# A change to a kernel

A Trainium2 kernel in Tile for eight cores. Each change is traced through the code before it is run; then its result is given, and at the end why.

## The inputs

From the reference program:

~~~python
kernel_name = 'mk_seq_postln_d1_jaxref_r4_8a79c0'
~~~

The reference program's inputs, by name, type and shape, before any split over the cores:

~~~text
L0_attn_hidden_states: bfloat16 [8, 1024, 256]
L0_attn_w_in: bfloat16 [1024, 256]
L0_attn_w_conv: bfloat16 [512, 1, 4]
L0_attn_w_xproj: bfloat16 [96, 512]
L0_attn_w_dt: bfloat16 [512, 64]
L0_attn_b_dt: bfloat16 [512]
L0_attn_A_log: bfloat16 [512, 16]
L0_attn_D: bfloat16 [512]
L0_attn_w_out: bfloat16 [256, 512]
L0_ffn_W_qkv: bfloat16 [256, 768]
L0_ffn_b_qkv: bfloat16 [768]
L0_ffn_W_gate: bfloat16 [256, 8]
L0_ffn_b_gate: bfloat16 [8]
L0_ffn_W_experts: bfloat16 [8, 256, 256]
L0_ffn_b_experts: bfloat16 [8, 256]
~~~

## The kernel

This version passes the check below.

~~~python
from contextlib import ExitStack
from concourse import mybir
AL = mybir.AluOpType
AF = mybir.ActivationFunctionType
AX = mybir.AxisListType
BF = mybir.dt.bfloat16
F32 = mybir.dt.float32
ET = mybir.EngineType
L = 1024
T = 128
NT = L // T
NS = 16
SAFE = 70.0
EPS = 1e-5
def input_shard_spec():
    return {"L0_attn_hidden_states": (("core_a", "core_b", "hbm"), None, None)}
class Threads:
    def __init__(self):
        self.slot = 0
        self.live = []
    def add(self, gen, prio):
        self.live.append([prio, self.slot, gen])
        self.live.sort(key=lambda t: t[0])
    def run(self, budget):
        for t in list(self.live):
            while budget > 0 and t[1] <= self.slot:
                try:
                    wait, cost = next(t[2])
                except StopIteration:
                    self.live.remove(t)
                    break
                t[1] = self.slot + wait
                budget -= cost
        self.slot += 1
def kernel(tc, ins, outs):
    with tc.manual_schedule(engines={ET.PE, ET.Activation, ET.DVE, ET.Pool}):
        body(tc, ins, outs)
def body(tc, ins, outs):
    nc = tc.nc
    out = outs[0]
    V, S, G, PE = nc.vector, nc.scalar, nc.gpsimd, nc.tensor
    x_in = ins["L0_attn_hidden_states"]
    w_in, w_conv = ins["L0_attn_w_in"], ins["L0_attn_w_conv"]
    w_xproj, w_dt, b_dt = ins["L0_attn_w_xproj"], ins["L0_attn_w_dt"], ins["L0_attn_b_dt"]
    A_log, Dp, w_out = ins["L0_attn_A_log"], ins["L0_attn_D"], ins["L0_attn_w_out"]
    W_qkv, b_qkv = ins["L0_ffn_W_qkv"], ins["L0_ffn_b_qkv"]
    W_gate, b_gate = ins["L0_ffn_W_gate"], ins["L0_ffn_b_gate"]
    W_e, b_e = ins["L0_ffn_W_experts"], ins["L0_ffn_b_experts"]
    combd = nc.dram_tensor("combd", [NT, 8 * T], BF)
    cdram = nc.dram_tensor("cdram", [NT, NS * T], BF)
    with ExitStack() as st:
        P1 = st.enter_context(tc.sbuf_pool(name="persist", bufs=1))
        W2 = st.enter_context(tc.sbuf_pool(name="work", bufs=2))
        stm = st.enter_context(ExitStack())
        WM = stm.enter_context(tc.sbuf_pool(name="mamba", bufs=2, side="right"))
        st0 = st.enter_context(ExitStack())
        P0 = st0.enter_context(tc.sbuf_pool(name="startup", bufs=1))
        psA = st.enter_context(tc.psum_pool(name="psA", bufs=2))
        psB = st.enter_context(tc.psum_pool(name="psB", bufs=2))
        psC = st.enter_context(tc.psum_pool(name="psC", bufs=1))
        def big(name="big"):
            return psA.tile([128, 1024], F32, tag="big", name=name)
        def dbxt(name="dbx"):
            return psB.tile([128, 512], F32, tag="dbx", name=name)
        def yt(name="y"):
            return psC.tile([128, 512], F32, tag="y", name=name)
        def pvt(name="pv"):
            return psC.tile([128, 512], F32, tag="pv", name=name)
        wcb = P0.tile([128, 4, 4], BF, name="wcb")
        nc.sync.dma_start(out=wcb[:], in_=w_conv[:, :, :].rearrange("(b p) o k -> p b (o k)", p=128))
        wi = P0.tile([128, 8, 256], BF, name="wi")
        wiv = w_in[:, :].rearrange("(b p) h -> p b h", p=128)
        nc.scalar.dma_start(out=wi[:, 0:4], in_=wiv[:, 0:4])
        xs = P1.tile([128, 8, 256], BF, name="xs")
        xv = x_in[0].rearrange("(b p) h -> p b h", p=128)
        nc.sync.dma_start(out=xs[:, 0:2], in_=xv[:, 0:2])
        alog = P0.tile([128, 4, 16], BF, name="alog")
        nc.scalar.dma_start(out=alog[:], in_=A_log[:, :].rearrange("(b p) n -> p b n", p=128))
        wx = P0.tile([96, 512], BF, name="wx")
        nc.sync.dma_start(out=wx[0:64, :], in_=w_xproj[0:64, :])
        nc.sync.dma_start(out=wx[64:80, :], in_=w_xproj[80:96, :])
        nc.sync.dma_start(out=wx[80:96, :], in_=w_xproj[64:80, :])
        wdt = P0.tile([128, 4, 64], BF, name="wdt")
        nc.sync.dma_start(out=wdt[:], in_=w_dt[:, :].rearrange("(b p) r -> p b r", p=128))
        bdtb = P0.tile([128, 4], BF, name="bdtb")
        db = P0.tile([128, 4], BF, name="db")
        with nc.allow_non_contiguous_dma(reason="small vectors"):
            nc.sync.dma_start(out=bdtb[:], in_=b_dt[:].rearrange("(b p) -> p b", p=128))
            nc.sync.dma_start(out=db[:], in_=Dp[:].rearrange("(b p) -> p b", p=128))
        nc.sync.dma_start(out=xs[:, 2:8], in_=xv[:, 2:8])
        nc.sync.dma_start(out=wi[:, 4:8], in_=wiv[:, 4:8])
        wo = P0.tile([128, 2, 512], BF, name="wo")
        nc.sync.dma_start(out=wo[:], in_=w_out[:, :].rearrange("(b p) d -> p b d", p=128))
        wq = P0.tile([128, 2, 512], BF, name="wq")
        nc.sync.dma_start(out=wq[:], in_=W_qkv[:, 0:512].rearrange("(b p) d -> p b d", p=128))
        wvg = P1.tile([128, 2, 264], BF, name="wvg")
        bvg = P1.tile([1, 264], BF, name="bvg")
        bqk = P0.tile([128, 8], BF, name="bqk")
        ident = P1.tile([128, 128], BF, name="ident")
        V.memset(ident[:], 1.0)
        G.affine_select(out=ident[:], in_=ident[:], pattern=[[-1, 128]], compare_op=AL.is_equal,
                        fill=0.0, base=0, channel_multiplier=1)
        wqk = P1.tile([128, 2, 2, NS, 32], BF, name="wqk")
        V.memset(wqk[:].rearrange("p a b c d -> p (a b c d)").bitcast(F32), 0.0)
        for _ in range(7):
            warm = yt("warm")
            PE.matmul(out=warm[:], lhsT=wqk[:, 0, 0, 0:4, :].rearrange("p a b -> p (a b)"),
                      rhs=wqk[:, 0].rearrange("p a b c -> p (a b c)")[:, 0:512], start=True, stop=True)
        xT = P0.tile([128, 2, L + 4], BF, name="xT")
        V.memset(xT[:, :, 0:3], 0.0)
        V.memset(bqk[:], 0.0)
        neghalf = P1.tile([128, 2], F32, name="neghalf")
        V.memset(neghalf[:], -0.5)
        ones1 = P1.tile([1, 128], BF, name="ones1")
        V.memset(ones1[:], 1.0)
        nc.sync.dma_start(out=wvg[:, :, 0:256], in_=W_qkv[:, 512:768].rearrange("(b p) d -> p b d", p=128))
        bq4 = b_qkv[0:512].rearrange("(qk g s i) -> s i qk g", qk=2, g=4, s=4)
        with nc.allow_non_contiguous_dma(reason="small"):
            nc.sync.dma_start(out=wvg[:, :, 256:264], in_=W_gate[:, :].rearrange("(b p) d -> p b d", p=128))
            for s in range(4):
                for q_ in range(2):
                    nc.sync.dma_start(out=bqk[32 * s:32 * s + 16, 4 * q_:4 * q_ + 4], in_=bq4[s, :, q_, :])
        nc.sync.dma_start(out=bvg[:, 0:256], in_=b_qkv[512:768].unsqueeze(0))
        nc.sync.dma_start(out=bvg[:, 256:264], in_=b_gate[:].unsqueeze(0))
        Apos = P1.tile([128, 4, 16], F32, name="Apos")
        S.activation(out=Apos[:], in_=alog[:], func=AF.Exp)
        Ad = WM.tile([128, 4, NS, 128], BF, name="Ad", bufs=1)
        def make_Ad(b):
            G.affine_select(out=Ad[:, b], in_=Apos[:, b, :].unsqueeze(2).to_broadcast([128, NS, 128]),
                            pattern=[[0, NS], [-1, 128]], compare_op=AL.is_equal, fill=0.0, base=0, channel_multiplier=1)
        make_Ad(0)
        dconv = P0.tile([128, 4, 4, 128], BF, name="dconv")
        for b in range(4):
            V.tensor_tensor(out=dconv[:, b], in0=ident[:].unsqueeze(1).to_broadcast([128, 4, 128]),
                            in1=wcb[:, b, :].unsqueeze(2).to_broadcast([128, 4, 128]), op=AL.mult)
        vaug = P1.tile([128, 8, NS, 32], BF, name="vaug")
        def load_xT(b0, nb):
            ps = big("xTp")
            for hb in range(2):
                for i in range(nb):
                    PE.matmul(out=ps[:, hb * 512 + i * 128: hb * 512 + (i + 1) * 128],
                              lhsT=xs[:, b0 + i, hb * 128:(hb + 1) * 128], rhs=ident[:], start=True, stop=True)
            S.copy(out=xT[:, :, 3 + b0 * 128: 3 + (b0 + nb) * 128],
                   in_=ps[:].rearrange("p (h t) -> p h t", h=2)[:, :, 0:nb * 128])
        load_xT(0, 2)
        wf = P0.tile([128, 4, 2, 4, 128], BF, name="wf")
        for b in range(4):
            ps = big("wfp")
            for hb in range(2):
                PE.matmul(out=ps[:, hb * 512:(hb + 1) * 512], lhsT=wi[:, b, hb * 128:(hb + 1) * 128],
                          rhs=dconv[:, b].rearrange("p k d -> p (k d)"), start=True, stop=True)
            o = wf[:, b].rearrange("p h k d -> p (h k d)")
            if b % 2 == 0:
                V.tensor_scalar(out=o, in0=ps[:], scalar1=0.5, scalar2=None, op0=AL.mult)
            else:
                S.activation(out=o, in_=ps[:], func=AF.Copy, scale=0.5)
        wxT = P1.tile([128, 4, 96], BF, name="wxT")
        ps = dbxt("wxp")
        for b in range(4):
            PE.matmul(out=ps[:, b * 96:(b + 1) * 96], lhsT=wx[:, b * 128:(b + 1) * 128], rhs=ident[0:96, 0:96],
                      start=True, stop=True)
        V.tensor_copy(out=wxT[:].rearrange("p b c -> p (b c)"), in_=ps[:, 0:384])
        wdT = P1.tile([64, 512], BF, name="wdT")
        ps = dbxt("wdp")
        for b in range(4):
            PE.matmul(out=ps[0:64, b * 128:(b + 1) * 128], lhsT=wdt[:, b, :], rhs=ident[:], start=True, stop=True)
        S.copy(out=wdT[:], in_=ps[0:64, 0:512])
        bdt = P1.tile([128, 4], F32, name="bdt")
        dd = P1.tile([128, 4], F32, name="dd")
        ddiag = P1.tile([128, 4, 128], BF, name="ddiag")
        wr = P0.tile([128, 2, 512], BF, name="wr")
        hs = P1.tile([128, 4, L], BF, name="hs")
        gt = P1.tile([128, 4, L], BF, name="gt")
        delta = P1.tile([128, 4, L], BF, name="delta")
        dtT = P1.tile([80, L], BF, name="dtT")
        Btok = P1.tile([128, NT, NS], F32, name="Btok")
        def silu_a(ps, n):
            th = P0.tile([128, 512], F32, tag="th", name="th", bufs=2)
            S.activation(out=th[:, 0:n], in_=ps, func=AF.Tanh)
            return th
        def silu_b(o, th, ps, n):
            V.scalar_tensor_tensor(out=o, in0=th[:, 0:n], scalar=1.0, in1=ps, op0=AL.add, op1=AL.mult)
        def hs_mm(ps, b, t0, n, lo, hi):
            kh = [(k, hb) for k in range(4) for hb in range(2)]
            for i in range(lo, hi):
                k, hb = kh[i]
                PE.matmul(out=ps[:, 0:n], lhsT=wf[:, b, hb, k, :], rhs=xT[:, hb, t0 + k: t0 + k + n],
                          start=(i == 0), stop=(i == 7))
        def g_mm(ps, b, t0, n):
            for hb in range(2):
                PE.matmul(out=ps[:, 0:n], lhsT=wr[:, hb, b * 128:(b + 1) * 128],
                          rhs=xT[:, hb, t0 + 3: t0 + 3 + n], start=(hb == 0), stop=(hb == 1))
        def pre_x(t0, n):
            ps = big("xdbl")
            for b in range(4):
                PE.matmul(out=ps[0:80, 0:n], lhsT=wxT[:, b, 0:80], rhs=hs[:, b, t0:t0 + n], start=(b == 0), stop=(b == 3))
            nb = n // 128
            for i in range(nb):
                tb = t0 // 128 + i
                for b in range(4):
                    PE.matmul(out=ps[:, 512 + i * NS: 512 + (i + 1) * NS], lhsT=hs[:, b, tb * 128:(tb + 1) * 128],
                              rhs=wxT[:, b, 80:96], start=(b == 0), stop=(b == 3))
            S.copy(out=dtT[:, t0:t0 + n], in_=ps[0:80, 0:n])
            V.tensor_copy(out=Btok[:, t0 // 128:t0 // 128 + nb, :],
                          in_=ps[:, 512:512 + nb * NS].rearrange("p (b n) -> p b n", n=NS))
            for c in range(t0 // T, (t0 + n) // T):
                nc.sync.dma_start(out=cdram[c].rearrange("(n t) -> n t", n=NS), in_=dtT[64:80, c * T:(c + 1) * T])
        def pre_d(t0, n, b0):
            ps = big("dtp")
            for i in range(2):
                PE.matmul(out=ps[:, i * 512: i * 512 + n], lhsT=wdT[:, (b0 + i) * 128:(b0 + i + 1) * 128],
                          rhs=dtT[0:64, t0:t0 + n], start=True, stop=True)
            for i in range(2):
                S.activation(out=delta[:, b0 + i, t0:t0 + n], in_=ps[:, i * 512: i * 512 + n], func=AF.Softplus,
                             bias=bdt[:, b0 + i:b0 + i + 1])
        def pre_gen(t0, n, gparts):
            load_xT(t0 // 128, n // 128)
            yield 1, 400
            pend = None
            for b in range(4):
                ps = pvt("inp")
                hs_mm(ps, b, t0, n, 0, 3)
                if pend:
                    pend()
                yield 0, 480
                hs_mm(ps, b, t0, n, 3, 6)
                yield 0, 480
                hs_mm(ps, b, t0, n, 6, 8)
                th = silu_a(ps[:, 0:n], n)
                yield 1, 400
                gs = []
                for t1, m in gparts:
                    pg = big("rsp")
                    g_mm(pg, b, t1, m)
                    tg = silu_a(pg[:, 0:m], m)
                    if not gs:
                        silu_b(hs[:, b, t0:t0 + n], th, ps[:, 0:n], n)
                    gs.append(1)
                    if len(gparts) > 1 and len(gs) == 1:
                        yield 1, 400
                        silu_b(gt[:, b, t1:t1 + m], tg, pg[:, 0:m], m)
                    else:
                        def pend(b=b, t1=t1, m=m, tg=tg, pg=pg):
                            silu_b(gt[:, b, t1:t1 + m], tg, pg[:, 0:m], m)
                yield 1, 400
            pend()
            pre_x(t0, n)
            yield 2, 700
            pre_d(t0, n, 0)
            yield 1, 400
            pre_d(t0, n, 2)
            pre_done.update(range(t0 // T, (t0 + n) // T))
            yield 1, 400
        zl = P1.tile([128, 4, NS], F32, name="zl")
        x1 = P1.tile([128, 8, 256], BF, name="x1")
        x1T = P1.tile([128, 2, L], BF, name="x1T")
        qk = P1.tile([128, 8, L], BF, name="qk")
        lg = P1.tile([128, 8, 8], F32, name="lg")
        comb = P1.tile([128, 8, 8], F32, name="comb")
        combb = P1.tile([128, 8, 8], BF, name="combb")
        woT = P1.tile([128, 4, 256], BF, name="woT")
        bqf = P1.tile([128, 8], F32, name="bqf")
        nm = P1.tile([128, 32], F32, name="nm")
        blkf = P1.tile([128, 4], F32, name="blkf")
        blk = P1.tile([128, 4], BF, name="blk")
        flag = P1.tile([1, 1], mybir.dt.int32, name="flag")
        def defer(n, fn):
            def gen():
                yield n, 0
                fn()
            g_ = gen()
            next(g_)
            th_.live.append([-1, th_.slot + n, g_])
            th_.live.sort(key=lambda t: t[0])
        chunk = {}
        pre_done = {0, 1}
        chunk_ready = set()
        def mprep_gen(j):
            t0 = j * T
            while j not in pre_done:
                yield 1, 0
            cb = WM.tile([128, NS, T], BF, tag="cb", name="cb")
            nc.sync.dma_start(out=cb[:].rearrange("p n t -> p (n t)"),
                              in_=cdram[j].unsqueeze(0).to_broadcast([128, NS * T]))
            Bd = WM.tile([128, NS, 128], BF, tag="Bd", name="Bd")
            G.affine_select(out=Bd[:], in_=Btok[:, j, :].unsqueeze(2).to_broadcast([128, NS, 128]),
                            pattern=[[0, NS], [-1, 128]], compare_op=AL.is_equal, fill=0.0, base=0, channel_multiplier=1)
            u = WM.tile([128, 4, T], BF, tag="u", name="u", bufs=1)
            V.tensor_tensor(out=u[:], in0=delta[:, :, t0:t0 + T], in1=hs[:, :, t0:t0 + T], op=AL.mult)
            uT = WM.tile([128, 512], BF, tag="uT", name="uT")
            chunk[j] = (cb, Bd, uT)
            yield 1, 0
            ps = big("uTp")
            for b in range(4):
                PE.matmul(out=ps[:, b * 128:(b + 1) * 128], lhsT=u[:, b, :], rhs=ident[:], start=True, stop=True)
            S.copy(out=uT[:], in_=ps[:, 0:512])
            chunk_ready.add(j)
            yield 1, 250
        steps = [(j, b) for j in range(NT) for b in range(4)]
        NSTEP = len(steps)
        atile, wtile, ztile, zctile, ytile = {}, {}, {}, {}, {}
        def dA(i, h):
            j, b = steps[i]
            if h == 0:
                atile[i] = WM.tile([128, NS, T], F32, tag="a", name="a", bufs=3)
            ps = big("ad")
            for n in range(8):
                PE.matmul(out=ps[:, n * T:(n + 1) * T], lhsT=Ad[:, b, 8 * h + n, :], rhs=delta[:, b, j * T:(j + 1) * T],
                          start=True, stop=True)
            S.activation(out=atile[i][:, 8 * h:8 * h + 8, :].rearrange("p n t -> p (n t)"), in_=ps[:], func=AF.Exp,
                         scale=-1.0)
        def wmem(i):
            j, b = steps[i]
            a = atile[i]
            if j > 0:
                w = WM.tile([128, NS], BF, tag="w", name="w", bufs=3)
                V.tensor_tensor(out=w[:], in0=a[:, :, 0], in1=zl[:, b, :], op=AL.mult)
                wtile[i] = w
            V.memset(a[:, :, 0:1], 0.0)
        dxt = {}
        def dbx(i, q):
            if i >= NSTEP:
                return
            j, b = steps[i]
            cb, Bd, uT = chunk[j]
            dx = dbxt()
            n0 = 4 * q
            PE.matmul(out=dx[:], lhsT=uT[:, b * 128:(b + 1) * 128],
                      rhs=Bd[:, n0:n0 + 4, :].rearrange("p n t -> p (n t)"), start=True, stop=(j == 0))
            if j > 0:
                PE.matmul(out=dx[:].rearrange("p (n t) -> p n t", n=4)[:, :, 0], lhsT=ident[:],
                          rhs=wtile[i][:, n0:n0 + 4], start=False, stop=True)
            dxt[(i, q)] = dx
        def scan(i, q):
            if q == 0:
                ztile[i] = WM.tile([128, NS, T], BF, tag="z", name="z", bufs=2)
            z, a = ztile[i], atile[i]
            V.tensor_tensor_scan(out=z[:, 4 * q:4 * q + 4, :].rearrange("p n t -> p (n t)"),
                                 data0=a[:, 4 * q:4 * q + 4, :].rearrange("p n t -> p (n t)"),
                                 data1=dxt.pop((i, q))[:], initial=0.0, op0=AL.mult, op1=AL.add)
        def zmul(i, h):
            j, b = steps[i]
            zc = WM.tile([128, 8, T], BF, tag="zc", name="zc", bufs=4)
            G.tensor_tensor(out=zc[:], in0=ztile[i][:, 8 * h:8 * h + 8, :], in1=chunk[j][0][:, 8 * h:8 * h + 8, :], op=AL.mult)
            zctile[(i, h)] = zc
        def ysum(i, h):
            j, b = steps[i]
            if b == 0 and h == 0:
                ytile[j] = yt()
            yp = ytile[j][:, b * T:(b + 1) * T]
            if h == 0:
                PE.matmul(out=yp, lhsT=ddiag[:, b, :], rhs=hs[:, b, j * T:(j + 1) * T], start=True, stop=False)
            zc = zctile.pop((i, h))
            for n in range(8):
                PE.matmul(out=yp, lhsT=ident[:], rhs=zc[:, n, :], start=False, stop=(h == 1 and n == 7))
        def ln_stats(r, tag):
            stt = W2.tile([128, 6], F32, tag="bst" + tag, name="bst")
            mv = W2.tile([128, 2], F32, tag="bmv" + tag, name="bmv")
            rs = W2.tile([128, 1], F32, tag="brs" + tag, name="brs")
            V.bn_stats(out=stt[:], in_=r)
            V.bn_aggr(out=mv[:], in_=stt[:])
            G.tensor_scalar(out=rs[:], in0=mv[:, 1:2], scalar1=EPS, scalar2=1.0, op0=AL.add, op1=AL.mult)
            G.tensor_tensor(out=rs[:], in0=rs[:], in1=neghalf[:, 0:1], op=AL.pow)
            return mv, rs
        posted = set()
        def post_gen(j):
            t0 = j * T
            yg = W2.tile([128, 4, T], BF, tag="yg", name="yg")
            V.tensor_tensor(out=yg[:], in0=ytile[j][:].rearrange("p (b t) -> p b t", b=4), in1=gt[:, :, t0:t0 + T], op=AL.mult)
            yield 1, 0
            po = big("po")
            for b in range(4):
                PE.matmul(out=po[:, 0:256], lhsT=yg[:, b, :], rhs=woT[:, b, :], start=(b == 0), stop=(b == 3))
            yield 1, 430
            r = W2.tile([128, 256], F32, tag="r", name="r")
            V.tensor_tensor(out=r[:], in0=po[:, 0:256], in1=xs[:, j, :], op=AL.add)
            mv, rs = ln_stats(r[:], "a")
            yield 5, 0
            V.tensor_scalar(out=x1[:, j, :], in0=r[:], scalar1=mv[:, 0:1], scalar2=rs[:], op0=AL.subtract, op1=AL.mult)
            yield 1, 0
            ps = big("x1Tp")
            for hb in range(2):
                PE.matmul(out=ps[:, hb * 128: (hb + 1) * 128], lhsT=x1[:, j, hb * 128:(hb + 1) * 128], rhs=ident[:],
                          start=True, stop=True)
            S.copy(out=x1T[:, :, t0:t0 + T], in_=ps[:, 0:256].rearrange("p (h t) -> p h t", h=2))
            yield 2, 150
            for qk_ in range(2):
                ps = big("qkp")
                for g in range(4):
                    for kb in range(2):
                        PE.matmul(out=ps[:, g * T:(g + 1) * T],
                                  lhsT=wqk[:, kb, qk_, 4 * g:4 * g + 4, :].rearrange("p h i -> p (h i)"),
                                  rhs=x1T[:, kb, t0:t0 + T], start=(kb == 0), stop=(kb == 1))
                def addb(ps=ps, qk_=qk_):
                    V.tensor_tensor(out=qk[:, 4 * qk_:4 * qk_ + 4, t0:t0 + T],
                                    in0=ps[:, 0:512].rearrange("p (g t) -> p g t", g=4),
                                    in1=bqf[:, 4 * qk_:4 * qk_ + 4].unsqueeze(2).to_broadcast([128, 4, T]), op=AL.add)
                defer(1, addb)
                yield 1, 430
            ps = big("vp")
            for kb in range(2):
                PE.matmul(out=ps[:, 0:264], lhsT=x1T[:, kb, t0:t0 + T], rhs=wvg[:, kb, :], start=(kb == 0), stop=False)
            PE.matmul(out=ps[:, 0:264], lhsT=ones1[:], rhs=bvg[:], start=False, stop=True)
            S.copy(out=vaug[:, j, :, 0:16], in_=ps[:, 0:256].rearrange("p (h d) -> p h d", h=NS))
            defer(1, lambda: V.tensor_copy(out=lg[:, j, :], in_=ps[:, 256:264]))
            posted.add(j)
            yield 2, 350
            sq = W2.tile([128, 8, T], BF, tag="sq", name="sq", bufs=1)
            G.tensor_tensor(out=sq[:], in0=qk[:, :, t0:t0 + T], in1=qk[:, :, t0:t0 + T], op=AL.mult)
            yield 5, 0
            ps = big("sqn")
            for g in range(8):
                PE.matmul(out=ps[:, 4 * g:4 * g + 4], lhsT=sq[:, g, :], rhs=blk[:], start=True, stop=True)
            yield 1, 100
            if j == 0:
                V.tensor_copy(out=nm[:], in_=ps[:, 0:32])
            else:
                V.tensor_tensor(out=nm[:], in0=nm[:], in1=ps[:, 0:32], op=AL.max)
            if j == NT - 1:
                yield 1, 0
                yield from guard_gen()
        def gate(a, b):
            n = b - a
            sh = [128, n, 8]
            m8 = W2.tile([128, 8, 8], F32, tag="m8", name="m8")[:, 0:n]
            e8 = W2.tile([128, 8, 8], F32, tag="e8", name="e8")[:, 0:n]
            mk = W2.tile([128, 8, 8], F32, tag="mk", name="mk")[:, 0:n]
            s8 = W2.tile([128, 8], F32, tag="s8", name="s8")[:, 0:n]
            for i in range(n):
                V.max(out=m8[:, i, :], in_=lg[:, a + i, :])
            V.tensor_tensor(out=e8, in0=lg[:, a:b, :], in1=m8[:, :, 0:1].to_broadcast(sh), op=AL.subtract)
            S.activation(out=e8, in_=e8, func=AF.Exp)
            yield 2, 0
            V.tensor_reduce(out=s8, in_=e8, op=AL.add, axis=AX.X)
            V.reciprocal(out=s8, in_=s8)
            V.tensor_tensor(out=mk, in0=lg[:, a:b, :], in1=m8[:, :, 1:2].to_broadcast(sh), op=AL.is_ge)
            V.tensor_tensor(out=e8, in0=e8, in1=mk, op=AL.mult)
            V.tensor_tensor(out=comb[:, a:b, :], in0=e8, in1=s8.unsqueeze(2).to_broadcast(sh), op=AL.mult)
            V.tensor_copy(out=combb[:, a:b, :], in_=comb[:, a:b, :])
            yield 1, 0
        acco = None
        late = {}
        pending = []
        adone = {}
        def flush():
            while pending:
                pending.pop(0)()
        def job(g, q0, qn, segs, addn):
            groups, cur, used = [], [], 0
            total = sum(n for _, _, n in segs)
            ng = -(-total // 512)
            size = -(-total // (ng * 128)) * 128
            for kb, qa, n in segs:
                while n:
                    m = min(n, size - used)
                    cur.append((kb, qa, m, used))
                    used += m
                    qa += m
                    n -= m
                    if used == size:
                        groups.append((cur, used))
                        cur, used = [], 0
            if cur:
                groups.append((cur, used))
            lastk, firstk = {}, {}
            for grp, _ in groups:
                for kb, qa, m, off in grp:
                    for c in range(qa, qa + m, 128):
                        firstk.setdefault(c, kb)
                        lastk[c] = kb
            box = {}
            for gi, (grp, used) in enumerate(groups):
                if any(kb == 7 for kb, _, _, _ in grp) and 7 not in posted:
                    flush()
                    yield from wait_post(7)
                pts = []
                for pr in range(2):
                    if pr == 0 and len(pending) >= 2:
                        pending.pop(0)()
                    sc = big("sc")
                    scv = sc[:].rearrange("p (h c) -> p h c", h=2)
                    for kb, qa, m, off in grp:
                        for h in range(2):
                            s = 2 * pr + h
                            PE.matmul(out=scv[:, h, off:off + m],
                                      lhsT=qk[32 * s:32 * s + 32, 4 + g, kb * 128:(kb + 1) * 128],
                                      rhs=qk[32 * s:32 * s + 32, g, qa:qa + m], start=True, stop=True,
                                      tile_position=(32 * s, 0), skip_group_check=True)
                    pt = W2.tile([128, 2, 512], BF, tag="pt", name="pt", bufs=6)
                    S.activation(out=pt[:, :, 0:used], in_=scv[:, :, 0:used], func=AF.Exp, scale=0.25)
                    pts.append(pt)
                    yield 1, 500
                def pvmm(gi=gi, grp=grp, pts=pts):
                    if gi == 0:
                        box["pv"] = yt("pv") if late.get("tail") and late["n"] % 2 else pvt()
                        late["n"] = late.get("n", 0) + 1
                    pv = box["pv"]
                    for kb, qa, m, off in grp:
                        c = 0
                        while c < m:
                            fl = (firstk[qa + c] == kb, lastk[qa + c] == kb)
                            e = c + 128
                            while e < m and (firstk[qa + e] == kb, lastk[qa + e] == kb) == fl:
                                e += 128
                            for s in range(4):
                                PE.matmul(out=pv[32 * s:32 * s + 32, qa + c - q0:qa + e - q0], lhsT=vaug[:, kb, 4 * g + s, :],
                                          rhs=pts[s // 2][:, s % 2, off + c:off + e], start=fl[0],
                                          stop=fl[1], tile_position=(0, 32 * s), skip_group_check=True)
                            c = e
                    def evac():
                        if addn:
                            V.tensor_tensor(out=late["acco"][:, g, q0:q0 + addn], in0=pv[:, 0:addn],
                                            in1=late["acco"][:, g, q0:q0 + addn], op=AL.add)
                        if qn > addn:
                            V.tensor_copy(out=late["acco"][:, g, q0 + addn:q0 + qn], in_=pv[:, addn:qn])
                    if gi == len(groups) - 1:
                        defer(1, evac)
                pending.append(pvmm)
        def stage_jobs(j):
            t = 128 * j
            for part in range(2):
                for g in range(4):
                    if part == 0 and j >= 4:
                        yield ("A", g, 0, 512, [(j, 0, 512)], 512)
                    elif part == 0 and j == 7:
                        pass
                    elif part == 1:
                        q0 = 512 if j >= 4 else 0
                        segs = ([(j, q0, t - q0)] if t > q0 else []) + [(kb, t, 128) for kb in range(j + 1)]
                        yield ("B", g, q0, t + 128 - q0, segs, t - q0)
        def open_late():
            st0.close()
            P9 = st.enter_context(tc.sbuf_pool(name="late", bufs=1))
            late["acco"] = P9.tile([128, 4, L], F32, name="acco")
            late["wex"] = P9.tile([128, 2, 8, 256], BF, name="wex")
            for kb in range(2):
                nc.sync.dma_start(out=late["wex"][:, kb], in_=W_e[:, kb * 128:(kb + 1) * 128, :].rearrange("e p f -> p e f"))
            late["be"] = P9.tile([8, 256], BF, name="be")
            nc.sync.dma_start(out=late["be"][:], in_=b_e[:, :])
            late["accm"] = P9.tile([128, 8, 256], F32, name="accm")
            late["mine"] = P9.tile([128, 8, 256], BF, name="mine")
        def wait_post(j):
            while j not in posted:
                yield 1, 0
        def master():
            yield from pre_gen(256, 384, [(0, 256), (256, 384)])
            yield from pre_gen(640, 384, [(640, 384)])
            open_late()
            yield from wait_post(1)
            for g in range(4):
                yield from job(g, 0, 256, [(0, 0, 256), (1, 0, 256)], 0)
            for j in range(2, 7):
                if j not in posted:
                    flush()
                yield from wait_post(j)
                for _, g, q0, qn, segs, addn in stage_jobs(j):
                    yield from job(g, q0, qn, segs, addn)
            flush()
            while not guarded:
                yield 1, 0
            yield 2, 0
            fallback()
            for g in range(4):
                yield from job(g, 0, 512, [(7, 0, 512)], 512)
            flush()
            defer(2, lambda: adone.update({0: True}))
            for g in range(4):
                yield from job(g, 512, 384, [(7, 512, 384)], 384)
            flush()
            defer(2, lambda: adone.update({1: True}))
            for g in range(4):
                yield from job(g, 896, 128, [(kb, 896, 128) for kb in range(8)], 0)
            flush()
            defer(2, lambda: adone.update({2: True}))
        guarded = []
        def guard_gen():
            nmb = W2.tile([128, 32], BF, tag="nmb", name="nmb", bufs=1)
            V.tensor_scalar(out=nmb[:], in0=nm[:], scalar1=1.02, scalar2=None, op0=AL.mult)
            yield 1, 0
            ps = big("nmT")
            PE.matmul(out=ps[0:32, 0:128], lhsT=nmb[:], rhs=ident[:], start=True, stop=True)
            yield 1, 0
            m32 = W2.tile([32, 1], BF, tag="m32", name="m32", bufs=1)
            V.tensor_reduce(out=m32[:], in_=ps[0:32, 0:128], op=AL.max, axis=AX.X)
            yield 1, 0
            ps = big("nmR")
            PE.matmul(out=ps[0:1, 0:32], lhsT=m32[:], rhs=ident[0:32, 0:32], start=True, stop=True)
            yield 1, 0
            row = W2.tile([1, 32], F32, tag="row", name="row", bufs=1)
            V.tensor_copy(out=row[:], in_=ps[0:1, 0:32])
            V.tensor_tensor(out=row[:, 0:16], in0=row[:, 0:16], in1=row[:, 16:32], op=AL.mult)
            V.tensor_reduce(out=row[:, 16:17], in_=row[:, 0:16], op=AL.max, axis=AX.X)
            V.tensor_scalar(out=row[:, 17:18], in0=row[:, 16:17], scalar1=16.0 * SAFE * SAFE, scalar2=None, op0=AL.is_le)
            V.tensor_copy(out=flag[:], in_=row[:, 17:18])
            guarded.append(1)
            yield 1, 0
        def fallback():
            safe = nc.values_load(flag[0:1, 0:1], min_val=0, max_val=1)
            with tc.If(safe < 1):
                mz = late["PT"].tile([128, 8, 4, 128], BF, name="mz")
                V.memset(mz[:].rearrange("p a b c -> p (a b c)").bitcast(F32), 0.0)
                for qb in range(8):
                    for g in range(4):
                        for s in range(4):
                            sc = big("msc")
                            for h in range(2):
                                PE.matmul(out=sc[:, h * 512:(h + 1) * 512],
                                          lhsT=qk[32 * s:32 * s + 32, g, qb * 128:(qb + 1) * 128],
                                          rhs=qk[32 * s:32 * s + 32, 4 + g, h * 512:(h + 1) * 512], start=True, stop=True,
                                          tile_position=(32 * s, 0), skip_group_check=True)
                            V.tensor_reduce(out=mz[:, qb, g, 32 * s + 16:32 * s + 17], in_=sc[:], op=AL.max, axis=AX.X)
                for qb in range(8):
                    for g in range(4):
                        ps = big("mT")
                        PE.matmul(out=ps[:, 0:128], lhsT=mz[:, qb, g, :], rhs=ident[:], start=True, stop=True)
                        V.tensor_tensor(out=qk[:, g, qb * 128:(qb + 1) * 128], in0=qk[:, g, qb * 128:(qb + 1) * 128],
                                        in1=ps[:, 0:128], op=AL.subtract)
                for g in range(4):
                    for q0, qn in ((0, 512), (512, 384)):
                        pv = pvt("pv")
                        for kb in range(7):
                            for pr in range(2):
                                sc = big("sc")
                                for h in range(2):
                                    s = 2 * pr + h
                                    PE.matmul(out=sc[:, h * 512:h * 512 + qn],
                                              lhsT=qk[32 * s:32 * s + 32, 4 + g, kb * 128:(kb + 1) * 128],
                                              rhs=qk[32 * s:32 * s + 32, g, q0:q0 + qn], start=True, stop=True,
                                              tile_position=(32 * s, 0), skip_group_check=True)
                                pt = W2.tile([128, 2, 512], BF, tag="pt", name="pt", bufs=6)
                                S.activation(out=pt[:, :, 0:qn], in_=sc[:].rearrange("p (h c) -> p h c", h=2)[:, :, 0:qn],
                                             func=AF.Exp, scale=0.25)
                                for h in range(2):
                                    s = 2 * pr + h
                                    PE.matmul(out=pv[32 * s:32 * s + 32, 0:qn], lhsT=vaug[:, kb, 4 * g + s, :],
                                              rhs=pt[:, h, 0:qn], start=(kb == 0), stop=(kb == 6),
                                              tile_position=(0, 32 * s), skip_group_check=True)
                        V.tensor_copy(out=late["acco"][:, g, q0:q0 + qn], in_=pv[:, 0:qn])
        def weights_gen():
            ps = big("wrp")
            for hb in range(2):
                for b in range(4):
                    PE.matmul(out=ps[:, hb * 512 + b * 128: hb * 512 + (b + 1) * 128],
                              lhsT=wi[:, 4 + b, hb * 128:(hb + 1) * 128], rhs=ident[:], start=True, stop=True)
            S.activation(out=wr[:].rearrange("p h d -> p (h d)"), in_=ps[:], func=AF.Copy, scale=0.5)
            yield 4, 430
            ps = big("wop")
            for b in range(4):
                for i in range(2):
                    PE.matmul(out=ps[:, b * 256 + i * 128: b * 256 + (i + 1) * 128], lhsT=wo[:, i, b * 128:(b + 1) * 128],
                              rhs=ident[:], start=True, stop=True)
            S.copy(out=woT[:].rearrange("p b c -> p (b c)"), in_=ps[:])
            yield 2, 430
            for kb in range(2):
                V.tensor_copy(out=wqk[:, kb, :, :, 0:16], in_=wq[:, kb, :].rearrange("p (a h i) -> p a h i", a=2, h=NS))
            yield 1, 0
            ind = P0.tile([128, 1], F32, name="ind")
            V.tensor_reduce(out=ind[:], in_=ident[:].rearrange("p (s i) -> p i s", s=4)[:, 16, :], op=AL.add, axis=AX.X)
            V.tensor_reduce(out=blkf[:], in_=ident[:].rearrange("p (s i) -> p s i", s=4), op=AL.add, axis=AX.X)
            V.tensor_copy(out=blk[:], in_=blkf[:])
            V.tensor_copy(out=bqf[:], in_=bqk[:])
            V.tensor_scalar(out=bqf[:, 4:8], in0=bqf[:, 4:8], scalar1=ind[:], scalar2=None, op0=AL.add)
            yield 1, 0
        pend = None
        for b in range(4):
            ps = big("inp")
            hs_mm(ps, b, 0, 256, 0, 8)
            th = silu_a(ps[:, 0:256], 256)
            if pend:
                pend()
            def pend(b=b, th=th, ps=ps):
                silu_b(hs[:, b, 0:256], th, ps[:, 0:256], 256)
        pend()
        V.tensor_copy(out=bdt[:], in_=bdtb[:])
        pre_x(0, 256)
        pre_d(0, 256, 0)
        pre_d(0, 256, 2)
        make_Ad(1)
        for _ in mprep_gen(0):
            pass
        dA(0, 0)
        dA(0, 1)
        dA(1, 0)
        dA(1, 1)
        wmem(0)
        dbx(0, 0)
        dbx(0, 1)
        V.tensor_copy(out=dd[:], in_=db[:])
        for b in range(4):
            V.tensor_scalar(out=ddiag[:, b, :], in0=ident[:], scalar1=dd[:, b:b + 1], scalar2=None, op0=AL.mult)
        V.memset(vaug[:].rearrange("p a b c -> p (a b c)").bitcast(F32), 0.0)
        V.memset(vaug[:, :, :, 16:17], 1.0)
        make_Ad(2)
        make_Ad(3)
        th_ = Threads()
        th_.add(weights_gen(), 0)
        th_.add(mprep_gen(1), 1)
        th_.add(master(), 9)
        for i in range(NSTEP):
            for q in range(4):
                if q in (0, 2) and i + 2 < NSTEP:
                    dA(i + 2, q // 2)
                if q == 1 and i + 1 < NSTEP:
                    wmem(i + 1)
                scan(i, q)
                if q == 1:
                    zmul(i, 0)
                    if i >= 1:
                        ysum(i - 1, 0)
                if q == 3:
                    if steps[i][0] < NT - 1:
                        V.tensor_copy(out=zl[:, steps[i][1], :], in_=ztile[i][:, :, T - 1])
                    zmul(i, 1)
                    if i >= 1:
                        ysum(i - 1, 1)
                        if steps[i][1] == 0:
                            th_.add(post_gen(steps[i][0] - 1), 2)
                if q == 1 and steps[i][1] == 1 and 1 <= steps[i][0] < NT - 1:
                    th_.add(mprep_gen(steps[i][0] + 1), 0)
                th_.run(900 if i < 7 else BUDGET)
                if q == 2 and steps[i][1] == 3 and i + 1 < NSTEP:
                    while steps[i + 1][0] not in chunk_ready:
                        th_.run(BUDGET)
                dbx(*((i, q + 2) if q < 2 else (i + 1, q - 2)))
        stm_tiles = None
        ysum(NSTEP - 1, 0)
        ysum(NSTEP - 1, 1)
        def moe_prep(tb):
            cT = PT.tile([8, 128], BF, tag="cT", name="cT", bufs=2)
            pc = dbxt("combT")
            PE.matmul(out=pc[0:8, 0:128], lhsT=combb[:, tb, :], rhs=ident[:], start=True, stop=True)
            yield 1, 0
            V.tensor_copy(out=cT[:], in_=pc[0:8, 0:128])
            nc.sync.dma_start(out=combd[tb].rearrange("(e t) -> e t", e=8), in_=cT[:])
            cB = PT.tile([128, 8, T], BF, tag="cB", name="cB", bufs=2)
            nc.sync.dma_start(out=cB[:].rearrange("p e t -> p (e t)"), in_=combd[tb].unsqueeze(0).to_broadcast([128, 8 * T]))
            xe = PT.tile([128, 2, 8, T], BF, tag="xe", name="xe", bufs=2)
            for hb in range(2):
                G.tensor_tensor(out=xe[:, hb], in0=cB[:],
                                in1=x1T[:, hb, tb * T:(tb + 1) * T].unsqueeze(1).to_broadcast([128, 8, T]), op=AL.mult)
            mprep[tb] = (cT, xe)
            yield 1, 0
        mprep = {}
        def moe_gen(tb):
            cT, xe = mprep.pop(tb)
            ps = dbxt("moep")
            PE.matmul(out=ps[:, 0:256], lhsT=cT[:], rhs=late["be"][:], start=True, stop=False)
            for i in range(16):
                hb, e = divmod(i, 8)
                PE.matmul(out=ps[:, 0:256], lhsT=xe[:, hb, e, :], rhs=late["wex"][:, hb, e, :], start=False, stop=(i == 15))
                if i % 4 == 3:
                    late["moe"] = True
                    yield 1, 0
            V.tensor_tensor(out=late["accm"][:, tb, :], in0=ps[:, 0:256], in1=x1[:, tb, :], op=AL.add)
        def fin_gen(a, b):
            n = b - a
            ab = PT.tile([128, n, 4, T], BF, name=f"ab{a}")
            r = PT.tile([128, n, 256], F32, name=f"r{a}")
            st6 = PT.tile([128, n, 6], F32, name=f"st{a}")
            mv = PT.tile([128, n, 2], F32, name=f"mv{a}")
            rs = PT.tile([128, n], F32, name=f"rs{a}")
            rc = PT.tile([128, n, NS], F32, name=f"rc{a}")
            for i in range(n):
                V.tensor_copy(out=ab[:, i], in_=late["acco"][:, :, (a + i) * T:(a + i + 1) * T])
            yield 2, 0
            for i in range(n):
                ps = dbxt("ftp")
                for g in range(4):
                    PE.matmul(out=ps[:, g * 128:(g + 1) * 128], lhsT=ab[:, i, g, :], rhs=ident[:], start=True, stop=True)
                yield 1, 0
                pv4 = ps[:].rearrange("p (h c) -> p h c", c=32)
                V.reciprocal(out=rc[:, i], in_=pv4[:, :, 16])
                V.tensor_tensor(out=r[:, i].rearrange("p (h d) -> p h d", d=16), in0=pv4[:, :, 0:16],
                                in1=rc[:, i].unsqueeze(2).to_broadcast([128, NS, 16]), op=AL.mult)
            while moed[0] < b:
                yield 1, 0
            V.tensor_tensor(out=r[:], in0=r[:], in1=late["accm"][:, a:b, :], op=AL.add)
            for i in range(n):
                V.bn_stats(out=st6[:, i], in_=r[:, i])
            for i in range(n):
                V.bn_aggr(out=mv[:, i], in_=st6[:, i])
            G.tensor_scalar(out=rs[:], in0=mv[:, :, 1], scalar1=EPS, scalar2=1.0, op0=AL.add, op1=AL.mult)
            G.tensor_tensor(out=rs[:], in0=rs[:], in1=neghalf[:, 0:1].to_broadcast([128, n]), op=AL.pow)
            yield 2, 0
            for i in range(n):
                V.tensor_scalar(out=late["mine"][:, a + i, :], in0=r[:, i], scalar1=mv[:, i, 0:1], scalar2=rs[:, i:i + 1],
                                op0=AL.subtract, op1=AL.mult)
        moed = [0]
        pieces = [(0, 4), (4, 7), (7, 8)]
        stm.close()
        PT = st.enter_context(tc.sbuf_pool(name="recv", bufs=1, side="right"))
        late["PT"] = PT
        every = [PT.tile([128, 8, (b - a) * 256], BF, name=f"every{q}") for q, (a, b) in enumerate(pieces)]
        with tc.collective(replica_groups=[list(range(8))], shared_outs=[e[:] for e in every], sems=len(pieces)) as cc:
            def send(q):
                a, b = pieces[q]
                cc.remote_dma_broadcast_einops(every[q][:], late["mine"][:, a:b].rearrange("p i c -> p (i c)"),
                                               remote_sem=cc.sems[q], repeat="R p f -> S p R f")
            late["tail"] = True
            def fin_thread():
                for q, (a, b) in enumerate(pieces):
                    while q not in adone:
                        yield 1, 0
                    yield from fin_gen(a, b)
                    send(q)
                    yield 1, 0
            def moe_thread():
                yield from gate(0, 7)
                for tb in range(2):
                    yield from moe_prep(tb)
                yield 4, 0
                for tb in range(NT):
                    yield from moe_gen(tb)
                    moed[0] = tb + 1
                    if tb + 2 == 7:
                        while 7 not in posted:
                            yield 1, 0
                        yield 2, 0
                        yield from gate(7, 8)
                    if tb + 2 < NT:
                        yield from moe_prep(tb + 2)
                    yield 1, 0
            th_.add(post_gen(7), 1)
            th_.add(moe_thread(), 10)
            th_.add(fin_thread(), 11)
            while th_.live:
                late["moe"] = False
                th_.run(1000)
                if not late["moe"] and 2 not in adone:
                    wps = dbxt("warm")
                    for _ in range(1):
                        PE.matmul(out=wps[:], lhsT=ident[:], rhs=wqk[:, 0].rearrange("p a b c -> p (a b c)")[:, 0:512],
                                  start=True, stop=True)
            for q in range(len(pieces)):
                cc.wait_inc(cc.sems[q], 16, acquire=[every[q][:]])
        ov = out[:, :, :].rearrange("r (b p) h -> p r b h", p=128)
        for q, (a, b) in enumerate(pieces):
            for tb in range(a, b):
                nc.sync.dma_start(
                    out=ov[:, :, tb, :], in_=every[q][:, :, (tb - a) * 256:(tb - a + 1) * 256])
BUDGET = 500
~~~

## The check

Each version is built for the chip and then run in the instruction-level simulator with its race detector on. The run must end, and the outputs must be finite and agree with the reference within bounds. A version can fail by a data race, a semaphore race, a deadlock, NaN or inf, wrong values, a read of memory that it has not written, or a refusal by the build. The simulator fills memory that was never written with NaN and refuses most reads of bytes that still belong to an earlier tile. Tile gives a tile its slot at its first write; tiles of one tag take their slots in the order in which the code first writes them, while other ready work may be reordered; a deadlock over slots is found when the kernel is built.

## Change 1, to the kernel above

~~~diff
--- before.py
+++ after.py
@@ -11,6 +11,7 @@
 NT = L // T
 NS = 16
 SAFE = 70.0
+EARLY = 2
 EPS = 1e-5
 def input_shard_spec():
     return {"L0_attn_hidden_states": (("core_a", "core_b", "hbm"), None, None)}
@@ -316,7 +317,8 @@
                 w = WM.tile([128, NS], BF, tag="w", name="w", bufs=3)
                 V.tensor_tensor(out=w[:], in0=a[:, :, 0], in1=zl[:, b, :], op=AL.mult)
                 wtile[i] = w
-            V.memset(a[:, :, 0:1], 0.0)
+        def wzero(i):
+            V.memset(atile[i][:, :, 0:1], 0.0)
         dxt = {}
         def dbx(i, q):
             if i >= NSTEP:
@@ -365,6 +367,7 @@
         posted = set()
         def post_gen(j):
             t0 = j * T
+            yield 1, 0
             yg = W2.tile([128, 4, T], BF, tag="yg", name="yg")
             V.tensor_tensor(out=yg[:], in0=ytile[j][:].rearrange("p (b t) -> p b t", b=4), in1=gt[:, :, t0:t0 + T], op=AL.mult)
             yield 1, 0
@@ -375,7 +378,7 @@
             r = W2.tile([128, 256], F32, tag="r", name="r")
             V.tensor_tensor(out=r[:], in0=po[:, 0:256], in1=xs[:, j, :], op=AL.add)
             mv, rs = ln_stats(r[:], "a")
-            yield 5, 0
+            yield (5 if j < NT - 1 else 2), 0
             V.tensor_scalar(out=x1[:, j, :], in0=r[:], scalar1=mv[:, 0:1], scalar2=rs[:], op0=AL.subtract, op1=AL.mult)
             yield 1, 0
             ps = big("x1Tp")
@@ -406,8 +409,8 @@
             posted.add(j)
             yield 2, 350
             sq = W2.tile([128, 8, T], BF, tag="sq", name="sq", bufs=1)
-            G.tensor_tensor(out=sq[:], in0=qk[:, :, t0:t0 + T], in1=qk[:, :, t0:t0 + T], op=AL.mult)
-            yield 5, 0
+            S.activation(out=sq[:], in_=qk[:, :, t0:t0 + T], func=AF.Square)
+            yield 2, 0
             ps = big("sqn")
             for g in range(8):
                 PE.matmul(out=ps[:, 4 * g:4 * g + 4], lhsT=sq[:, g, :], rhs=blk[:], start=True, stop=True)
@@ -417,7 +420,6 @@
             else:
                 V.tensor_tensor(out=nm[:], in0=nm[:], in1=ps[:, 0:32], op=AL.max)
             if j == NT - 1:
-                yield 1, 0
                 yield from guard_gen()
         def gate(a, b):
             n = b - a
@@ -553,19 +555,25 @@
                 if j not in posted:
                     flush()
                 yield from wait_post(j)
-                for _, g, q0, qn, segs, addn in stage_jobs(j):
-                    yield from job(g, q0, qn, segs, addn)
+                for part, g, q0, qn, segs, addn in stage_jobs(j):
+                    if j < 6 or part == "A" or g < EARLY:
+                        yield from job(g, q0, qn, segs, addn)
             flush()
+            late["hold"] = True
             while not guarded:
                 yield 1, 0
-            yield 2, 0
+            yield 1, 0
             fallback()
+            late["hold"] = False
             for g in range(4):
                 yield from job(g, 0, 512, [(7, 0, 512)], 512)
             flush()
             defer(2, lambda: adone.update({0: True}))
             for g in range(4):
-                yield from job(g, 512, 384, [(7, 512, 384)], 384)
+                if g < EARLY:
+                    yield from job(g, 512, 384, [(7, 512, 384)], 384)
+                else:
+                    yield from job(g, 512, 384, [(kb, 768, 128) for kb in range(8)] + [(6, 512, 256), (7, 512, 256)], 256)
             flush()
             defer(2, lambda: adone.update({1: True}))
             for g in range(4):
@@ -616,9 +624,9 @@
                         V.tensor_tensor(out=qk[:, g, qb * 128:(qb + 1) * 128], in0=qk[:, g, qb * 128:(qb + 1) * 128],
                                         in1=ps[:, 0:128], op=AL.subtract)
                 for g in range(4):
-                    for q0, qn in ((0, 512), (512, 384)):
+                    for q0, qn, nk in ((0, 512, 7), (512, 384, 7) if g < EARLY else (512, 256, 6)):
                         pv = pvt("pv")
-                        for kb in range(7):
+                        for kb in range(nk):
                             for pr in range(2):
                                 sc = big("sc")
                                 for h in range(2):
@@ -633,7 +641,7 @@
                                 for h in range(2):
                                     s = 2 * pr + h
                                     PE.matmul(out=pv[32 * s:32 * s + 32, 0:qn], lhsT=vaug[:, kb, 4 * g + s, :],
-                                              rhs=pt[:, h, 0:qn], start=(kb == 0), stop=(kb == 6),
+                                              rhs=pt[:, h, 0:qn], start=(kb == 0), stop=(kb == nk - 1),
                                               tile_position=(0, 32 * s), skip_group_check=True)
                         V.tensor_copy(out=late["acco"][:, g, q0:q0 + qn], in_=pv[:, 0:qn])
         def weights_gen():
@@ -683,6 +691,7 @@
         dA(1, 0)
         dA(1, 1)
         wmem(0)
+        wzero(0)
         dbx(0, 0)
         dbx(0, 1)
         V.tensor_copy(out=dd[:], in_=db[:])
@@ -702,14 +711,16 @@
                     dA(i + 2, q // 2)
                 if q == 1 and i + 1 < NSTEP:
                     wmem(i + 1)
+                if q == 2 and i + 1 < NSTEP:
+                    wzero(i + 1)
                 scan(i, q)
+                if q == 0 and i >= 1 and steps[i - 1][0] < NT - 1:
+                    V.tensor_copy(out=zl[:, steps[i - 1][1], :], in_=ztile[i - 1][:, :, T - 1])
                 if q == 1:
                     zmul(i, 0)
                     if i >= 1:
                         ysum(i - 1, 0)
                 if q == 3:
-                    if steps[i][0] < NT - 1:
-                        V.tensor_copy(out=zl[:, steps[i][1], :], in_=ztile[i][:, :, T - 1])
                     zmul(i, 1)
                     if i >= 1:
                         ysum(i - 1, 1)
@@ -735,6 +746,8 @@
             cB = PT.tile([128, 8, T], BF, tag="cB", name="cB", bufs=2)
             nc.sync.dma_start(out=cB[:].rearrange("p e t -> p (e t)"), in_=combd[tb].unsqueeze(0).to_broadcast([128, 8 * T]))
             xe = PT.tile([128, 2, 8, T], BF, tag="xe", name="xe", bufs=2)
+            while late.get("hold"):
+                yield 1, 0
             for hb in range(2):
                 G.tensor_tensor(out=xe[:, hb], in0=cB[:],
                                 in1=x1T[:, hb, tb * T:(tb + 1) * T].unsqueeze(1).to_broadcast([128, 8, T]), op=AL.mult)
@@ -805,18 +818,18 @@
                     send(q)
                     yield 1, 0
             def moe_thread():
-                yield from gate(0, 7)
+                yield from gate(0, 6)
                 for tb in range(2):
                     yield from moe_prep(tb)
                 yield 4, 0
                 for tb in range(NT):
                     yield from moe_gen(tb)
                     moed[0] = tb + 1
-                    if tb + 2 == 7:
-                        while 7 not in posted:
+                    if tb + 2 in (6, 7):
+                        while tb + 2 not in posted:
                             yield 1, 0
                         yield 2, 0
-                        yield from gate(7, 8)
+                        yield from gate(tb + 2, tb + 3)
                     if tb + 2 < NT:
                         yield from moe_prep(tb + 2)
                     yield 1, 0
@@ -824,13 +837,7 @@
             th_.add(moe_thread(), 10)
             th_.add(fin_thread(), 11)
             while th_.live:
-                late["moe"] = False
                 th_.run(1000)
-                if not late["moe"] and 2 not in adone:
-                    wps = dbxt("warm")
-                    for _ in range(1):
-                        PE.matmul(out=wps[:], lhsT=ident[:], rhs=wqk[:, 0].rearrange("p a b c -> p (a b c)")[:, 0:512],
-                                  start=True, stop=True)
             for q in range(len(pieces)):
                 cc.wait_inc(cc.sems[q], 16, acquire=[every[q][:]])
         ov = out[:, :, :].rearrange("r (b p) h -> p r b h", p=128)
~~~

### Trace

1. The hunks in order.
 - `EARLY = 2` is new.
 - `wmem` loses its memset to a new `wzero(i)`, which writes column 0 of tag `a`.
 - `post_gen` gets a leading `yield 1, 0`, a shorter wait for j = 7, and `sq` on ScalarE instead of GpSimd. A yield before `guard_gen` goes.
 - `master` skips the j = 6 part-B jobs for g = 2, 3, sets `late["hold"]`, shortens a yield, and issues a three-group job for those g later.
 - `fallback` gains `nk`.
 - Step loop: `wzero(0)`, then `wzero(i + 1)` at q = 2. The `zl` copy moves from q = 3 of step i to q = 0 of step i + 1.
 - `moe_prep` spins on `hold`. `moe_thread` gates 0..5, then 6, then 7.
 - The warm matmuls on tag `dbx` go.

2. `wzero`. Does column 0 get zeroed after `wmem` reads it and before the scan? In step i, `wmem(i + 1)` runs at q = 1 and `wzero(i + 1)` at q = 2, both on VectorE. `scan(i + 1, 0)` comes a step later. For i = 0, `wzero(0)` follows `wmem(0)`. `atile[i + 1]` was filled by `dA` a step earlier. The last trip is guarded by `i + 1 < NSTEP`. Every `a` is zeroed once.

3. The `zl` copy. `wmem(i + 1)` in step i reads `zl[:, b]` from step i - 3, whose copy is now issued at q = 0 of step i - 2. At the end, `wmem(31)` in step 30 reads the state of step 27, copied in step 28 under `steps[i - 1][0] < NT - 1`. The overwrite of `zl[b]` by step i follows `wmem(i)`, which was issued in step i - 1. Tag `z` has two buffers: at step i, `scan(i, 0)` takes the slot of z(i - 2), whose copy was issued in step i - 1. No cycle and no stale read.

4. The leading yield against tag `y`, which has one buffer. `post_gen(j)` is added at step (j+1, 0), q = 3; call that slot s0. The read `in0=ytile[j]` is now issued at s1, which is q = 0 of step (j+1, 1). The next `yt()` is called by `ysum(i - 1, 0)` at q = 1 of that step, a slot later. Can budget push the read past it? Older posts run first at priority 2. Their timeline is po s2, r s3, x1 s8, x1T s9, qk s11 and s12, v s13, sq s15, sqn s17, so at s17 = s1 the older one costs 100 of 500. `mprep_gen` starts at s2. The read keeps its slot, with one slot to spare.

5. The tail is tighter. `post_gen(7)` is added after the loop (slot 128) and now reads `ytile[7]` at slot 129. Meanwhile `late["tail"]` is true, and `yt("pv") if late.get("tail") and late["n"] % 2` may claim the same slot of `y` at 128. If so, the matmul on PE would wait for the read by `yg`, while the `evac` from `defer(1, evac)` at priority -1 would precede `yg` on VectorE: a deadlock. This needs a count.

6. `posted` gets j at slot 16j + 32: 48, 64, 80, 96, 112, 128. The two `pre_gen` passes take about 40 slots, so the first four jobs run from 48 to 55, the queue is flushed, and j = 2 starts at 64. Each job step has `yield 1, 500`, so one step per slot and two slots per group. Posts cost at most 430 in a slot, so no slot is lost. For j = 3 to 5 the post runs before `master` in its slot or earlier, so nothing is flushed.

7. Groups from slot 64: j = 2 has 640 columns, two groups per job, 8 in all; j = 3 has 8; j = 4 has 4 + 8; j = 5 has 4, then 8. Slot 128 is the start of group 32, the first B group of j = 5. The rule `len(pending) >= 2` pops group 30, part A of g = 2. Tiles taken before it: 4 + 4 + 4 + 8 + 2 = 22. `late["n"] % 2` is 0, so `pvt()` is used. The first `yt("pv")` is group 31 at slot 130, after `yg` at slot 129. The suspected cycle does not form, though by only a slot.

8. Shorter waits for post 7. `x1` at slot 133 needs `rs` from GpSimd, issued at 131. `moe_prep(0)` reaches its `xe` multiply only at 132 or later, behind `rs` on GpSimd, and its `cT` copy is ahead of `x1` on VectorE. Dropping the yield before `nmb` leaves two VectorE instructions in a row on `nm`. The Trainium skill (VectorE) says a same-engine read after write needs a semaphore; `nm` and `nmb` are ordinary tiles, so Tile emits it.

9. `sq` by `S.activation(..., func=AF.Square)`: SBUF bf16 in and out, 8 × 128 elements per partition, legal on ScalarE, and Square is in the skill's list of functions. The last `addb` is issued at s13, `sq` at s15, its matmuls at s17.

10. PSUM `big` has two buffers, and the shifted slots move po, qkp and sqn against `dA`. Can VectorE be stuck before the reader? Between po (q = 1) and `r` (q = 2) VectorE has `wzero` and `scan(i, 2)`. The scan's `dbx` was issued two slots before, and `pvmm` precedes `sc` on PE. At sqn, PE's order is sqn, `pvmm`, `sc`, and `nm` follows at s18 after an `evac` that needs only `pvmm`. Nothing VectorE meets first depends on the blocked PE instruction.

11. The late job for g = 2, 3 has 8 × 128 + 256 + 256 = 1536 columns: three groups of 512, being kb 0..3 at 768, kb 4..7 at 768, then kb 6 and 7 at 512. Columns 512..767 already hold kb 0..5 from j = 4 and 5, so `addn` = 256 adds and 768..895 is copied. `start` for kb 6 clears the bank's bits in its quadrant, as the skill's PSUM page describes, but not data; columns 768.. were finished by kb 7 in group 1. kb 7 then accumulates on bits that kb 6 set. Every key is counted once.

12. `fallback`: the conditional binds to the second tuple only, giving three-tuples in both cases. For g ≥ 2 it rebuilds 512..767 over six keys with stop at `nk - 1`, matching the late job. Evacuations deferred by the flush have priority -1, so they come before `fallback` one slot later even when `guarded` was already set.

13. `hold`: can it trap the threads? `master` waits for `guarded`, set by `post_gen(7)`, which waits on no other thread. `moe_prep` resumes after `late["hold"] = False`. The `xe` tile has no write until then.

14. Gates. At slot 128 `gate(0, 6)` reads `lg[0..5]`; `lg[5]` was written at slot 113. `lg[6]` comes at 129, and gates 6 and 7 wait for `posted` plus two slots, each before its `moe_prep`. The warm matmuls had no reader, and no wait that another access needs goes with them.

15. Weighing: no fault stands. The riskiest access is the delayed read of `ytile[7]` beside `yt("pv")`; the even `late["n"]` of 22 at slot 128 closes it, with `yg` at 129 ahead of the first odd tile at 130. That count rests on the slot budgets, which leaves some doubt. The forecast is a pass.

Verdict before the run: it passes the check (chance of passing: 83 in 100).

### Result

The version passed the check.

## Why change 1 passed

A near version read memory that it had not written, or went out of bounds:

~~~text
concourse.bass_interp.WorkerFailure: Worker process crashed during simulation: 1 (exit code 1), 2 (exit code 1), 3 (exit code 1), 4 (exit code 1), 5 (exit code 1), 6 (exit code 1), 7 (exit code 1), 8 (exit code 1)
Worker 1 raised RuntimeError: Attempt to read data for sbuf tensor lg_242 (id: 44) accessed memory that's uninitialized
(The other workers' errors are in this exception's `raised`, and on stderr.)
~~~

From that version to this one:

~~~diff
--- before.py
+++ after.py
@@ -819,5 +819,5 @@
                     yield 1, 0
             def moe_thread():
-                yield from gate(0, 7)
+                yield from gate(0, 6)
                 for tb in range(2):
                     yield from moe_prep(tb)
@@ -826,9 +826,9 @@
                     yield from moe_gen(tb)
                     moed[0] = tb + 1
-                    if tb + 2 == 7:
-                        while 7 not in posted:
+                    if tb + 2 in (6, 7):
+                        while tb + 2 not in posted:
                             yield 1, 0
                         yield 2, 0
-                        yield from gate(7, 8)
+                        yield from gate(tb + 2, tb + 3)
                     if tb + 2 < NT:
                         yield from moe_prep(tb + 2)
~~~

The place where it could most easily have broken is `lg[6]`. The new first `yield 1, 0` in `post_gen` moves the acts of posts 0 to 6, as far as `sq`, one slot later. `post_gen(6)` is added at slot 115, so it reaches `posted.add(j)` at slot 128, and its `defer(1, lambda: V.tensor_copy(out=lg[:, j, :], ...))` is issued at 129.

`moe_thread` starts at slot 128. The near version's `gate(0, 7)` there issues `V.max(out=m8[:, i, :], in_=lg[:, a + i, :])` for row 6 ahead of its only writer. That agrees with the message, which names `lg_242` and "uninitialized"; the row is not named, but 6 is the only one of 0..6 unwritten by then.

This version calls `gate(0, 6)`, and row 5 was copied at 113. Row 6 waits for `while tb + 2 not in posted` and then `yield 2, 0`, which outlasts the one-slot defer.

In the passing kernel `gate(0, 7)` was safe: the same copy came at 128, and its priority of -1 put it before `moe_thread` at 10.

The rule comes from code and message: Tile orders a read after writes already issued, and cannot supply one issued later.

On a chip. No chip run of this version is shown, and a pass in the simulator leaves that open.

The trace in hindsight. Step 14 decided it: "lg[6] comes at 129", while `gate(0, 6)` runs at 128 and stops at row 5. The near version's crash agrees with that slot count for row 6.

No step's conclusion is false, but step 4's "with one slot to spare" overstates the margin: `ysum(i - 1, 0)` at q = 1 comes before that quarter's `th_.run`, so a read of `ytile[j]` one slot later would already follow the next `yt()`.

Step 6's "about 40 slots" for the two `pre_gen` passes is an estimate; the 22 tiles of step 7 recount correctly if the first four jobs end before slot 64. The deadlock imagined in step 5, with an odd count at slot 128, was not run; the pass shows only that this version has no such cycle. Step 15 ranks that access as riskiest, whereas the near version broke at `lg`, which step 14 had already closed.

To carry over. When a change delays a producer thread by a slot, recount the slot at which its deferred writes are issued against every consumer that starts at a fixed point without testing a flag, as `gate` does on `lg`.
